# adaLN-modulated transformer block: LayerNorm, attention, block-quantised FFN, residuals

A Trainium2 kernel in raw Bass, and a series of changes to it. Each change is traced through the code, then its result is given.

The kernel processes 16 batches in 8 pairs, with each engine's stream built by `run_pipeline`, so that one body of 16 slots computes first-pass scores for batch b + 1, softmax and values for batch b, and the projection, second norm and FFN for b - 1 and b - 2. SP moves data, replicates Q and K and places the row maxima; Pool normalises, modulates and quantises; ScalarE evacuates PSUM and takes exponentials; DVE takes maxima and statistics and adds residuals; PE does every matmul and transpose. Q and K are split into high and low float32r parts, and the maximum is folded into a second score matmul as two extra rows. Buffers such as x_early, ps_pre, ps_o and bffn_b are reused from one batch or pair to the next. Nothing but explicit semaphore counts, most of them built by `after`, and the order of each engine's own stream keeps writers and readers apart.

## The inputs

The reference program's inputs, by name, type and shape:

~~~text
L0_attn_x: float32 [16, 256, 128]
L0_attn_W_qkv: float32 [128, 384]
L0_attn_b_qkv: float32 [384]
L0_attn_W_out: float32 [128, 128]
L0_attn_b_out: float32 [128]
L0_ffn_weight: float32 [128, 128]
L0_ffn_bias: float32 [128]
L0_c: float32 [16, 128]
L0_wmod: float32 [128, 768]
~~~

## The kernel

This version passes the check below.

~~~python
from contextlib import ExitStack
import concourse.bass as bass
from concourse import mybir
F32 = mybir.dt.float32
F32R = mybir.dt.float32r
FP8 = mybir.dt.float8e4
ALU = mybir.AluOpType
ACT = mybir.ActivationFunctionType
AX_X = mybir.AxisListType.X
P = 128
NB = 16
T = 256
QT = T // P
E = 128
H = 16
D = E // H
NPAIR = NB // 2
TP = 2 * T
BLK = 32
NBLK = QT * E // BLK
FP6_MAX = 7.5
SUB = 64.0
SCALE_FLOOR = 1e-30
LN_EPS = 1e-5
HALF = H // 2
GROUPS = [(0, 3), (3, 3), (6, 2), (8, 3), (11, 3), (14, 2)]
GROUP_OF = [g for g, (_, n) in enumerate(GROUPS) for _ in range(n)]
PLACE_OF = [i for _, n in GROUPS for i in range(n)]
ROWS = 96
NREP = 11
P1_BANK = [0, 1, 2] * 5 + [1]
P1_BACK = [next(k for k in range(1, 17) if P1_BANK[(s - k) % 16] == P1_BANK[s]) for s in range(16)]
P2_HEAD = [8 * (u // 8) + 2 * (u % 4) + (u % 8) // 4 for u in range(16)]
def adaln_block(nc, x, w_qkv, b_qkv, w_out, b_out, w_ffn, b_ffn, cond, w_mod, out):
    mod_rows_dram = nc.dram_tensor("mod_rows_dram", [NB, 4 * E], F32, kind="Internal").ap()
    with ExitStack() as ctx:
        def sb(name, shape, dt=F32):
            return ctx.enter_context(nc.sbuf_tensor(name, shape, dt))
        def ps(name, shape):
            return ctx.enter_context(nc.psum_tensor(name, shape, F32))
        def sem(name):
            return ctx.enter_context(nc.semaphore(name))
        ident = sb("ident", [P, P])
        wqkv_sb = sb("wqkv_sb", [P, 3 * E])
        bqkv_col = sb("bqkv_col", [P, 3])
        wout_raw = sb("wout_raw", [P, E])
        wout_sc = sb("wout_sc", [P, E])
        bout_bc = sb("bout_bc", [P, E])
        bffn_bc = sb("bffn_bc", [P, E])
        bv_bc = sb("bv_bc", [P, E])
        attn_bias = sb("attn_bias", [P, E])
        c_sb = sb("c_sb", [NB, E])
        c_exp = sb("c_exp", [NB, E])
        c_den = sb("c_den", [NB, E])
        c_sig = sb("c_sig", [NB, E])
        c_silu = sb("c_silu", [NB, E])
        cT = sb("cT", [P, NB])
        wmod_sb = sb("wmod_sb", [P, 6 * E])
        shiftT = sb("shiftT", [P, NB])
        scaleT = sb("scaleT", [P, NB])
        rows_raw = sb("rows_raw", [NB, 4, E])
        rows_mag = sb("rows_mag", [NB, 4, E])
        mod_rows = sb("mod_rows", [NB, 4, E])
        wf_sb = sb("wf_sb", [P, E])
        wf_amax = sb("wf_amax", [P, E // BLK])
        wf_sc = sb("wf_sc", [P, E // BLK])
        wf_rs = sb("wf_rs", [P, E // BLK])
        wf_q = sb("wf_q", [P, E], FP8)
        wf_d = sb("wf_d", [P, E])
        wfT = sb("wfT", [P, E])
        ones_bc = sb("ones_bc", [P, P])
        ones_row = sb("ones_row", [2, TP], F32R)
        minus_half = sb("minus_half", [P, 4])
        minus_one = sb("minus_one", [P, 4])
        eps_t = sb("eps_t", [P, 4])
        x_early = sb("x_early", [P, 2, QT, E])
        st1 = sb("st1", [P, 4, 6])
        mv1 = sb("mv1", [P, 4, 2])
        ve1 = sb("ve1", [P, 4])
        nm1 = sb("nm1", [P, 4])
        rstd1 = sb("rstd1", [P, 4])
        xhat = sb("xhat", [P, 4, E])
        hT = sb("hT", [P, 2, TP])
        qk_full_sb = sb("qk_full_sb", [P, 2, TP])
        qk_parts = sb("qk_parts", [P, 2, 2, 4, TP], F32R)
        q_pad = sb("q_pad", [P, 2, H, 2, T], F32R)
        k_rep = sb("k_rep", [P, 2, len(GROUPS), 2, T], F32R)
        v_aug = sb("v_aug", [P, 2, QT * (H // 2), 3, 2 * D])
        neg_max = sb("neg_max", [P, 2, QT, HALF])
        max_parts = sb("max_parts", [P, QT, P], F32R)
        maxT = sb("maxT", [16, 2, T], F32R)
        probs = sb("probs", [P, 2, 4, TP])
        rows_sign, rows_sgn2, rows_neg, rows_abs = (
            probs[0:NB, 1, i, :].rearrange("b (a n) -> b a n", a=4) for i in range(4))
        oT = sb("oT", [P, TP])
        inv_den = sb("inv_den", [P, QT, H])
        o_norm = sb("o_norm", [P, QT, E])
        onT = sb("onT", [P, T])
        modb = sb("modb", [P, 2, 4, E])
        x_late = sb("x_late", [P, 2, QT, E])
        wout_b = sb("wout_b", [P, 2, E])
        bias_b = sb("bias_b", [P, E])
        x_res = sb("x_res", [P, 2, QT, E])
        x1 = sb("x1", [P, QT, E])
        st2 = sb("st2", [P, QT, 6])
        mv2 = sb("mv2", [P, QT, 2])
        ve2 = sb("ve2", [P, QT])
        nm2 = sb("nm2", [P, QT])
        rstd2 = sb("rstd2", [P, QT])
        xh2 = sb("xh2", [P, QT, E])
        xm2 = sb("xm2", [P, QT, E])
        h2 = sb("h2", [P, QT, E])
        amax = sb("amax", [P, NBLK])
        sc64 = sb("sc64", [P, NBLK])
        rs64 = sb("rs64", [P, NBLK])
        hq = sb("hq", [P, QT, E], FP8)
        hd = sb("hd", [P, QT, E])
        hdT = sb("hdT", [P, T])
        wf_b = sb("wf_b", [P, E])
        bffn_b = sb("bffn_b", [P, E])
        x1b = sb("x1b", [P, QT, E])
        out_sb = sb("out_sb", [P, QT, E])
        ps_p1 = ps("ps_p1", [P, 3, 512])
        ps_p2 = ps("ps_p2", [P, 2, 512])
        ps_o = ps("ps_o", [P, 512])
        ps_post = ps("ps_post", [P, 512])
        ps_pre = ps("ps_pre", [P, 512])
        c_loaded = sem("c_loaded")
        weights_loaded = sem("weights_loaded")
        ident_zero = sem("ident_zero")
        ident_ready = sem("ident_ready")
        ones_ready = sem("ones_ready")
        ones_placed = sem("ones_placed")
        cexp_ready = sem("cexp_ready")
        dve_setup = sem("dve_setup")
        silu_ready = sem("silu_ready")
        cT_full = sem("cT_full")
        cT_ready = sem("cT_ready")
        mod_full = sem("mod_full")
        modT_ready = sem("modT_ready")
        rows_ready = sem("rows_ready")
        rows_stored = sem("rows_stored")
        wfd_ready = sem("wfd_ready")
        bv_ready = sem("bv_ready")
        const_full = sem("const_full")
        const_ready = sem("const_ready")
        pads_dve = sem("pads_dve")
        pads_act = sem("pads_act")
        pads_pool = sem("pads_pool")
        x_early_in = sem("x_early_in")
        x_late_in = sem("x_late_in")
        modb_in = [sem("modb_in0"), sem("modb_in1")]
        st1_done = sem("st1_done")
        stats1_ready = sem("stats1_ready")
        norm1_steps = sem("norm1_steps")
        xhat_ready = sem("xhat_ready")
        xT_full = sem("xT_full")
        hT_saved = sem("hT_saved")
        q_full = sem("q_full")
        q_saved = sem("q_saved")
        k_full = sem("k_full")
        k_saved = sem("k_saved")
        low_ready = sem("low_ready")
        parts_copied = sem("parts_copied")
        laid_out = [sem("laid_out0"), sem("laid_out1")]
        v_full = sem("v_full")
        v_saved = sem("v_saved")
        p1_full = sem("p1_full")
        max_done = sem("max_done")
        max_high = sem("max_high")
        max_split = sem("max_split")
        maxT_full = sem("maxT_full")
        maxT_saved = sem("maxT_saved")
        max_placed = [sem("max_placed0"), sem("max_placed1")]
        p2_full = sem("p2_full")
        exp_done = sem("exp_done")
        pv_done = sem("pv_done")
        oT_saved = sem("oT_saved")
        o_full = sem("o_full")
        den_ready = sem("den_ready")
        o_ready = sem("o_ready")
        onT_full = sem("onT_full")
        onT_saved = sem("onT_saved")
        bias_b_ready = sem("bias_b_ready")
        wout_b_ready = sem("wout_b_ready")
        x_res_ready = sem("x_res_ready")
        y_full = sem("y_full")
        x1_ready = sem("x1_ready")
        st2_done = sem("st2_done")
        stats2_ready = sem("stats2_ready")
        norm2_steps = sem("norm2_steps")
        h2_ready = sem("h2_ready")
        amax_ready = sem("amax_ready")
        sc_ready = sem("sc_ready")
        scales_ready = sem("scales_ready")
        hq_ready = sem("hq_ready")
        hd_ready = sem("hd_ready")
        hdT_full = sem("hdT_full")
        hdT_saved = sem("hdT_saved")
        wf_b_ready = sem("wf_b_ready")
        bffn_b_ready = sem("bffn_b_ready")
        x1b_ready = sem("x1b_ready")
        f_full = sem("f_full")
        out_ready = sem("out_ready")
        out_stored = sem("out_stored")
        def has_batch(b):
            return not isinstance(b, int) or 0 <= b < NB
        def has_pair(p):
            return not isinstance(p, int) or 0 <= p < NPAIR
        def after(batches, per=1, extra=0, total=NB):
            value = per * batches + extra if extra else per * batches
            return min(value, per * total) if isinstance(batches, int) else value
        def wait(eng, *needs):
            needs = [(s, n) for s, n in needs if not isinstance(n, int) or n > 0]
            needs = [(s, n if isinstance(n, int) else eng.to_reg(n)) for s, n in needs]
            for s, n in needs:
                eng.wait_ge(s, n)
        def wait_apart(eng, *needs):
            needs = [(s, n if isinstance(n, int) else eng.to_reg(n)) for s, n in needs]
            if not all(isinstance(n, int) for _, n in needs):
                eng.wait_ge(bv_ready, 1)
            wait(eng, *needs)
        def run_pipeline(eng, pair_step):
            for p in range(-2, NPAIR + 1):
                pair_step(p, 2 * p, p % 2)
        x_tok = x.rearrange("b (p t) e -> p b t e", t=QT)
        out_tok = out.rearrange("b (p t) e -> p b t e", t=QT)
        block = ctx.enter_context(nc.Block())
        @block.sync
        def _(sp):
            sp.dma_start(c_sb[:, :], cond).then_inc(c_loaded, 16)
            sp.dma_start(x_early[:, :, :, :], x_tok[:, 0:2]).then_inc(x_early_in, 16)
            for dst, src in ((wmod_sb[:, :], w_mod), (wqkv_sb[:, :], w_qkv), (wout_raw[:, :], w_out),
                             (wf_sb[:, :], w_ffn)):
                sp.dma_start(dst, src).then_inc(weights_loaded, 16)
            for t in range(3):
                sp.dma_start(bqkv_col[:, t:t + 1], b_qkv[t * E:(t + 1) * E].rearrange("(p a) -> p a", a=1)
                             ).then_inc(weights_loaded, 16)
            for dst, src in ((bout_bc, b_out), (bffn_bc, b_ffn)):
                sp.dma_start(dst[:, :], src.rearrange("(a n) -> a n", a=1).to_broadcast([P, E])
                             ).then_inc(weights_loaded, 16)
            sp.wait_ge(ones_ready, 1)
            sp.dma_start(k_rep[ROWS:ROWS + 2, :, :, :, :].bitcast(F32).rearrange("r a g e t -> r (a g) (e t)"),
                         ones_row[:, :].bitcast(F32).unsqueeze(1).to_broadcast([2, 2 * len(GROUPS), TP])
                         ).then_inc(ones_placed, 16)
            def lay_out(p, par, half, first, last):
                jobs = [(GROUPS[g][0], GROUPS[g][1], g) for g in range(3 * half, 3 * half + 3)]
                jobs = [j for h0, n, g in jobs for j in [(1, h0, n, g)] + [(0, h0 + i, 1, i) for i in range(n)]]
                for kind, h0, n, at in jobs[first:last]:
                    src = qk_parts[D * h0:D * (h0 + n), par, kind, :, :].bitcast(F32)
                    if kind:
                        dst = k_rep[0:32 * n, par, at, :, :]
                    else:
                        dst = q_pad[32 * at:32 * at + 32, par, h0, :, :]
                    sp.dma_start(dst.bitcast(F32), src).then_inc(laid_out[half], 16)
            def place_max(b, par, e, half):
                wait(sp, (maxT_saved, after(b, 2, half + 1)))
                sp.dma_start(q_pad[ROWS:ROWS + 2, par, HALF * half:HALF * half + HALF, e, :].bitcast(F32),
                             maxT[:, half, :].bitcast(F32)).then_inc(max_placed[half], 16)
            def load_modb(b, e):
                wait(sp, (h2_ready, after(b - 1)), (wf_b_ready, after(b - 1)), (bffn_b_ready, after(b - 1)))
                sp.dma_start(modb[:, e, :, :].rearrange("p a n -> p (a n)"),
                             mod_rows_dram[bass.ds(b, 1), :].to_broadcast([P, 4 * E])).then_inc(modb_in[e], 16)
            def store(b):
                wait(sp, (out_ready, after(b + 1)))
                sp.dma_start(out_tok[:, bass.ds(b, 1)].rearrange("p a t e -> p (a t) e"), out_sb[:, :, :]
                             ).then_inc(out_stored, 16)
            def pair_step(p, b0, par):
                if isinstance(p, int) and p == 0:
                    sp.wait_ge(rows_stored, 16)
                if has_pair(p + 2) and not (isinstance(p, int) and p == -2):
                    wait(sp, (xhat_ready, after(p + 2, total=NPAIR)))
                    sp.dma_start(x_early[:, :, :, :], x_tok[:, bass.ds(2 * p + 4, 2)]).then_inc(x_early_in, 16)
                if has_batch(b0):
                    load_modb(b0, 0)
                if has_pair(p + 1):
                    wait(sp, (parts_copied, after(p + 2, 32, total=NPAIR)), (p2_full, after(b0, 16)))
                    if isinstance(p, int) and p == -1:
                        sp.wait_ge(pads_dve, 1)
                        sp.wait_ge(pads_act, 1)
                        sp.wait_ge(pads_pool, 5)
                    lay_out(p + 1, 1 - par, 0, 0, 4)
                if has_batch(b0):
                    place_max(b0, par, 0, 1)
                if has_pair(p + 1):
                    lay_out(p + 1, 1 - par, 0, 4, NREP)
                if has_batch(b0 - 2):
                    store(b0 - 2)
                if has_pair(p + 1):
                    lay_out(p + 1, 1 - par, 1, 0, 3)
                if has_batch(b0 + 1):
                    place_max(b0 + 1, par, 1, 0)
                if has_pair(p + 1):
                    lay_out(p + 1, 1 - par, 1, 3, 8)
                if has_batch(b0 + 1):
                    load_modb(b0 + 1, 1)
                if has_pair(p + 1):
                    lay_out(p + 1, 1 - par, 1, 8, NREP)
                if has_batch(b0 + 1):
                    place_max(b0 + 1, par, 1, 1)
                if has_batch(b0 - 1):
                    store(b0 - 1)
                if has_pair(p + 2):
                    wait(sp, (q_saved, after(p + 3, 2, total=NPAIR)), (low_ready, after(p + 2, 2, 1, NPAIR)))
                    sp.dma_start(qk_parts[:, par, 0, 2:4, :].bitcast(F32), qk_parts[:, par, 0, 0:2, :].bitcast(F32)
                                 ).then_inc(parts_copied, 16)
                if has_pair(p + 1):
                    wait(sp, (x_res_ready, after(b0 + 2)))
                    sp.dma_start(x_late[:, :, :, :], x_tok[:, bass.ds(b0 + 2, 2)]).then_inc(x_late_in, 16)
                if has_pair(p + 2):
                    wait(sp, (k_saved, after(p + 3, 2, total=NPAIR)), (low_ready, after(p + 3, 2, total=NPAIR)))
                    sp.dma_start(qk_parts[:, par, 1, 1:4:2, :].bitcast(F32), qk_parts[:, par, 1, 0:3:2, :].bitcast(F32)
                                 ).then_inc(parts_copied, 16)
                if has_batch(b0 + 2):
                    place_max(b0 + 2, 1 - par, 0, 0)
            sp.wait_ge(rows_ready, 1)
            sp.dma_start(mod_rows_dram, mod_rows[:, :, :].rearrange("b a n -> b (a n)")).then_inc(rows_stored, 16)
            run_pipeline(sp, pair_step)
            sp.wait_ge(out_stored, 16 * NB)
        @block.gpsimd
        def _(pool):
            pool.memset(ident[:, :], 0.0).then_inc(ident_zero, 1)
            pool.wait_ge(ident_zero, 1)
            pool.affine_select(out=ident[:, :], in_=ident[:, :], compare_op=ALU.not_equal, fill=1.0, base=0,
                               pattern=[[-1, P]], channel_multiplier=1).then_inc(ident_ready, 1)
            pool.memset(ones_row[:, :].bitcast(F32), 1.0).then_inc(ones_ready, 1)
            pool.memset(minus_half[:, :], -0.5).then_inc(pads_pool, 1)
            pool.memset(minus_one[:, :], -1.0).then_inc(pads_pool, 1)
            pool.memset(eps_t[:, :], LN_EPS).then_inc(pads_pool, 1)
            pool.memset(max_parts[:, :, :].bitcast(F32), 0.0).then_inc(pads_pool, 1)
            pool.memset(q_pad[:, 1, :, :, :].bitcast(F32), 0.0).then_inc(pads_pool, 1)
            def norm_steps(mv, ve, nm, rstd, steps, n, base):
                pool.tensor_tensor(ve[:, 0:n], mv[:, :, 1], eps_t[:, 0:n], ALU.add).then_inc(steps, 1)
                pool.tensor_tensor(nm[:, 0:n], mv[:, :, 0], minus_one[:, 0:n], ALU.mult).then_inc(steps, 1)
                wait(pool, (steps, base(2)))
                pool.tensor_tensor(rstd[:, 0:n], ve[:, 0:n], minus_half[:, 0:n], ALU.pow).then_inc(steps, 1)
                wait_apart(pool, (steps, base(3)))
            def split_max(b, half):
                wait_apart(pool, (max_done, after(b, 16, 8 * half + 8)), (maxT_full, after(b, 2, half)))
                pool.tensor_copy(max_parts[:, :, 0:HALF], neg_max[:, half, :, :]).then_inc(max_high, 1)
                wait(pool, (max_high, after(b, 2, half + 1)))
                pool.tensor_tensor(max_parts[:, :, HALF:2 * HALF], neg_max[:, half, :, :],
                                   max_parts[:, :, 0:HALF].bitcast(F32), ALU.subtract).then_inc(max_split, 1)
            def normalise1(p):
                wait(pool, (stats1_ready, after(p + 1, total=NPAIR)), (xT_full, after(p, total=NPAIR)))
                norm_steps(mv1, ve1, nm1, rstd1, norm1_steps, 4, lambda k: after(p, 3, k, NPAIR))
                for n in range(4):
                    ins = pool.tensor_scalar(xhat[:, n, :], x_early[:, n // 2, n % 2, :], nm1[:, n:n + 1],
                                             rstd1[:, n:n + 1], ALU.add, ALU.mult)
                ins.then_inc(xhat_ready, 1)
            def low_part(p, par, kind, saved):
                wait(pool, (saved, after(p + 1, 2, total=NPAIR)))
                pool.tensor_tensor(qk_parts[:, par, kind, 1 + kind, :], qk_full_sb[:, kind, :],
                                   qk_parts[:, par, kind, 0, :].bitcast(F32), ALU.subtract).then_inc(low_ready, 1)
            def modulate2(b, e):
                wait(pool, (stats2_ready, after(b + 1)))
                norm_steps(mv2, ve2, nm2, rstd2, norm2_steps, QT, lambda k: after(b, 5, k))
                for n in range(QT):
                    ins = pool.tensor_scalar(xh2[:, n, :], x1[:, n, :], nm2[:, n:n + 1], rstd2[:, n:n + 1],
                                             ALU.add, ALU.mult)
                ins.then_inc(norm2_steps, 1)
                wait(pool, (norm2_steps, after(b, 5, 4)))
                pool.tensor_tensor(xm2[:, :, :], xh2[:, :, :], modb[:, e, 2:3, :].to_broadcast([P, QT, E]), ALU.mult
                                   ).then_inc(norm2_steps, 1)
                wait(pool, (norm2_steps, after(b, 5, 5)))
                pool.tensor_tensor(h2[:, :, :], xm2[:, :, :], modb[:, e, 1:2, :].to_broadcast([P, QT, E]), ALU.add
                                   ).then_inc(h2_ready, 1)
            def quantise(b):
                blocks = lambda t: t[:, :, :].rearrange("p t (k n) -> p (t k) n", n=BLK)
                wait_apart(pool, (scales_ready, after(b + 1)), (hdT_full, after(b)))
                pool.tensor_tensor(blocks(hq), blocks(h2), rs64[:, :].unsqueeze(2).to_broadcast([P, NBLK, BLK]),
                                   ALU.mult, saturate=False).then_inc(hq_ready, 1)
                wait_apart(pool, (hq_ready, after(b + 1)))
                pool.tensor_tensor(blocks(hd), blocks(hq), sc64[:, :].unsqueeze(2).to_broadcast([P, NBLK, BLK]),
                                   ALU.mult).then_inc(hd_ready, 1)
            def ffn_weights(b, e):
                wait(pool, (f_full, after(b)), (x1b_ready, after(b)))
                pool.tensor_tensor(wf_b[:, :], wfT[:, :], modb[:, e, 3, :], ALU.mult).then_inc(wf_b_ready, 1)
                pool.tensor_tensor(bffn_b[:, :], bffn_bc[:, :], modb[:, e, 3, :], ALU.mult).then_inc(bffn_b_ready, 1)
            def residual2(b):
                wait(pool, (bffn_b_ready, after(b + 1)), (out_ready, after(b)))
                pool.tensor_tensor(x1b[:, :, :], x1[:, :, :], bffn_b[:, :].unsqueeze(1).to_broadcast([P, QT, E]),
                                   ALU.add).then_inc(x1b_ready, 1)
            def attn_weights(b, p, e):
                wait(pool, (modb_in[e], after(p + 1, 16, total=NPAIR)), (y_full, after(b - 1)))
                pool.tensor_tensor(wout_b[:, e, :], wout_sc[:, :], modb[:, e, 0, :], ALU.mult
                                   ).then_inc(wout_b_ready, 1)
                pool.tensor_tensor(bias_b[:, :], attn_bias[:, :], modb[:, e, 0, :], ALU.mult
                                   ).then_inc(bias_b_ready, 1)
                wait(pool, (bias_b_ready, after(b + 1)), (x_late_in, after(p + 1, 16, total=NPAIR)),
                     (x1_ready, after(b - 1)))
                pool.tensor_tensor(x_res[:, e, :, :], x_late[:, e, :, :],
                                   bias_b[:, :].unsqueeze(1).to_broadcast([P, QT, E]), ALU.add
                                   ).then_inc(x_res_ready, 1)
            def pair_step(p, b0, par):
                for e in range(2):
                    b = b0 + e
                    if isinstance(b, int) and b == 0:
                        pool.wait_ge(const_ready, 1)
                    if has_batch(b):
                        split_max(b, 1)
                    if has_batch(b):
                        attn_weights(b, p, e)
                    if e == 0 and has_pair(p + 2):
                        normalise1(p + 2)
                    if has_batch(b - 1):
                        ffn_weights(b - 1, 1 - e)
                    if e == 1 and has_pair(p + 2):
                        low_part(p + 2, par, 0, q_saved)
                    if has_batch(b + 1):
                        split_max(b + 1, 0)
                    if has_batch(b - 1):
                        modulate2(b - 1, 1 - e)
                    if e == 1 and has_pair(p + 2):
                        low_part(p + 2, par, 1, k_saved)
                    if has_batch(b - 1):
                        quantise(b - 1)
                        residual2(b - 1)
            pool.wait_ge(pads_pool, 5)
            run_pipeline(pool, pair_step)
        @block.scalar
        def _(act):
            act.wait_ge(c_loaded, 16)
            act.activation(c_exp[:, :], c_sb[:, :], ACT.Exp, scale=-1.0).then_inc(cexp_ready, 1)
            act.wait_ge(ident_ready, 1)
            act.activation(q_pad[:, 0, HALF:H, :, :].rearrange("p h e t -> p h (e t)"),
                           ident[:, 0:1].unsqueeze(2).to_broadcast([P, HALF, TP]), ACT.Copy, scale=0.0
                           ).then_inc(pads_act, 1)
            act.wait_ge(modT_ready, 1)
            act.wait_ge(weights_loaded, 16 * 9)
            def save_hT(p, b0, par):
                for e in range(2):
                    wait(act, (xT_full, after(p + 1, total=NPAIR)), (v_full, after(2 * p - 2)))
                    col = bass.ds(2 * p + e, 1)
                    act.activation(hT[:, par, e * T:(e + 1) * T], ps_pre[:, e * T:(e + 1) * T], ACT.Identity,
                                   scale=scaleT[:, col], bias=shiftT[:, col]).then_inc(hT_saved, 1)
            def save_qk(p, par, kind, full, saved):
                wait(act, (full, after(p + 1, total=NPAIR)), (low_ready, after(p, 2, total=NPAIR)),
                     (laid_out[0], after(p - 1, 16 * NREP, total=NPAIR)),
                     (laid_out[1], after(p - 1, 16 * NREP, total=NPAIR)))
                bias = bqkv_col[:, kind:kind + 1]
                act.activation(qk_full_sb[:, kind, :], ps_pre[:, :], ACT.Identity, bias=bias).then_inc(saved, 1)
                act.activation(qk_parts[:, par, kind, 0, :], ps_pre[:, :], ACT.Identity, bias=bias).then_inc(saved, 1)
            def save_v(b, e):
                wait(act, (v_full, after(b + 1)), (pv_done, after(b - 1, 4)))
                act.activation(v_aug[:, e, :, 0:3:2, 0:D],
                               ps_pre[:, 0:T].rearrange("p (n r d) -> p n r d", r=2, d=D), ACT.Copy
                               ).then_inc(v_saved, 1)
            def save_maxT(b, half):
                wait(act, (maxT_full, after(b, 2, half + 1)), (max_placed[half], after(b, 16)))
                act.activation(maxT[:, half, :], ps_pre[0:16, 0:T], ACT.Copy).then_inc(maxT_saved, 1)
            def exponentials(b, u):
                v = u // 4
                needs = [(p2_full, after(b, 16, u + 1))]
                if u % 4 == 0:
                    needs.append((pv_done, after(b, 4, v - 1)))
                wait(act, *needs)
                act.activation(probs[:, v % 2, u % 4, :], ps_p2[:, u % 2, :], ACT.Exp).then_inc(exp_done, 1)
            def save(b, full, reader, dst, src, saved, per=1):
                wait(act, (full, after(b + 1, per)), (reader, after(b)))
                act.activation(dst, src, ACT.Copy).then_inc(saved, 1)
            def pair_step(p, b0, par):
                for e in range(2):
                    b = b0 + e
                    for s in range(16):
                        if has_batch(b):
                            exponentials(b, s)
                        if s == 0 and has_batch(b - 2):
                            save(b - 2, hdT_full, f_full, hdT[:, :], ps_post[:, 0:T], hdT_saved)
                        if s == 1 and has_batch(b - 1):
                            save(b - 1, pv_done, o_full, oT[:, :], ps_o[:, :], oT_saved, 4)
                        if s == 2 and has_batch(b):
                            save_maxT(b, 1)
                        if s == 4 and has_batch(b + 1):
                            save_v(b + 1, 1 - e)
                        if s == 5 and has_batch(b - 1):
                            save(b - 1, onT_full, y_full, onT[:, :], ps_post[:, 0:T], onT_saved)
                        if s == 5 and e == 1 and has_pair(p + 2):
                            save_qk(p + 2, par, 0, q_full, q_saved)
                        if s == 8 and e == 1 and has_pair(p + 2):
                            save_qk(p + 2, par, 1, k_full, k_saved)
                        if s == 11 and has_batch(b + 1):
                            save_maxT(b + 1, 0)
                        if s == 14 and e == 0 and has_pair(p + 2):
                            save_hT(p + 2, b0, par)
            run_pipeline(act, pair_step)
        @block.vector
        def _(dve):
            done = [0]
            def step(ins):
                done[0] += 1
                ins.then_inc(dve_setup, 1)
                return done[0]
            dve.wait_ge(cexp_ready, 1)
            n = step(dve.tensor_scalar(c_den[:, :], c_exp[:, :], 1.0, None, ALU.add))
            dve.wait_ge(dve_setup, n)
            n = step(dve.reciprocal(c_sig[:, :], c_den[:, :]))
            dve.wait_ge(dve_setup, n)
            dve.tensor_tensor(c_silu[:, :], c_sb[:, :], c_sig[:, :], ALU.mult).then_inc(silu_ready, 1)
            def stats1(p):
                wait(dve, (x_early_in, after(p + 1, 16, total=NPAIR)), (xhat_ready, after(p, total=NPAIR)))
                for n in range(4):
                    ins = dve.bn_stats(st1[:, n, :], x_early[:, n // 2, n % 2, :])
                ins.then_inc(st1_done, 1)
                wait_apart(dve, (st1_done, after(p + 1, total=NPAIR)))
                for n in range(4):
                    ins = dve.bn_aggr(mv1[:, n, :], st1[:, n, :])
                ins.then_inc(stats1_ready, 1)
            stats1(0)
            dve.wait_ge(cT_full, 1)
            dve.tensor_copy(cT[:, :], ps_pre[:, 0:NB]).then_inc(cT_ready, 1)
            dve.wait_ge(mod_full, 1)
            dve.tensor_copy(shiftT[:, :], ps_post[:, 0:NB])
            dve.tensor_scalar(scaleT[:, :], ps_post[:, NB:2 * NB], 1.0, None, ALU.add).then_inc(modT_ready, 1)
            rows_full = ps_o[0:NB, :].rearrange("b (a n) -> b a n", a=4)
            n = step(dve.tensor_copy(rows_raw[:, :, :], rows_full))
            dve.wait_ge(dve_setup, n)
            step(dve.tensor_scalar(rows_sign[:, :, :], rows_raw[:, :, :], 0.0, 2.0, ALU.is_ge, ALU.mult))
            step(dve.tensor_scalar(rows_neg[:, :, :], rows_raw[:, :, :], -1.0, None, ALU.mult))
            dve.tensor_copy(mod_rows[:, 1, :], rows_raw[:, 1, :])
            dve.tensor_scalar(mod_rows[:, 2, :], rows_raw[:, 2, :], 1.0, None, ALU.add)
            dve.wait_ge(dve_setup, done[0])
            step(dve.tensor_scalar(rows_sgn2[:, :, :], rows_sign[:, :, :], 1.0, None, ALU.subtract))
            n = step(dve.tensor_tensor(rows_abs[:, :, :], rows_raw[:, :, :], rows_neg[:, :, :], ALU.max))
            dve.wait_ge(dve_setup, n)
            n = step(dve.tensor_scalar(rows_mag[:, :, :], rows_abs[:, :, :], 0.25, None, ALU.max))
            dve.wait_ge(dve_setup, n)
            dve.tensor_tensor(mod_rows[:, 0:4:3, :], rows_sgn2[:, 0:4:3, :], rows_mag[:, 0:4:3, :], ALU.mult
                              ).then_inc(rows_ready, 1)
            dve.memset(q_pad[:, 0, 0:HALF, :, :].bitcast(F32), 0.0)
            dve.memset(k_rep[64:96, :, 2:len(GROUPS):3, :, :].bitcast(F32), 0.0)
            dve.memset(v_aug[:, :, :, 0:3:2, D:2 * D], 1.0)
            dve.memset(v_aug[:, :, :, 1, :], 0.0).then_inc(pads_dve, 1)
            dve.wait_ge(weights_loaded, 16 * 9)
            wblk = lambda t: t[:, :].rearrange("p (k n) -> p k n", n=BLK)
            spread = lambda t: t[:, :].unsqueeze(2).to_broadcast([P, E // BLK, BLK])
            n = step(dve.tensor_reduce(wf_amax[:, :], wblk(wf_sb), AX_X, ALU.max, apply_absolute_value=True))
            dve.wait_ge(dve_setup, n)
            n = step(dve.tensor_scalar(wf_sc[:, :], wf_amax[:, :], SUB / FP6_MAX, SUB * SCALE_FLOOR, ALU.mult, ALU.max))
            dve.wait_ge(dve_setup, n)
            n = step(dve.reciprocal(wf_rs[:, :], wf_sc[:, :]))
            dve.wait_ge(dve_setup, n)
            n = step(dve.tensor_tensor(wblk(wf_q), wblk(wf_sb), spread(wf_rs), ALU.mult, saturate=False))
            dve.wait_ge(dve_setup, n)
            dve.tensor_tensor(wblk(wf_d), wblk(wf_q), spread(wf_sc), ALU.mult).then_inc(wfd_ready, 1)
            n = step(dve.memset(ones_bc[:, :], 1.0))
            dve.tensor_scalar(wout_sc[:, :], wout_raw[:, :], float(E) ** -0.5, None, ALU.mult)
            dve.wait_ge(dve_setup, n)
            dve.tensor_scalar(bv_bc[:, :], ones_bc[:, :], bqkv_col[:, 2:3], None, ALU.mult
                              ).then_inc(bv_ready, 1)
            dve.wait_ge(const_full, 1)
            dve.tensor_copy(wfT[:, :], ps_p1[:, 0, 0:E])
            dve.tensor_tensor(attn_bias[:, :], ps_p1[:, 1, 0:E], bout_bc[:, :], ALU.add).then_inc(const_ready, 1)
            def maxima(b, h):
                half = h // HALF
                needs = [(p1_full, after(b, 16, h + 1))]
                if h % HALF == 0:
                    needs.append((max_split, after(b - 1, 2, half + 1)))
                wait(dve, *needs)
                dve.tensor_reduce(neg_max[:, half, :, h % HALF],
                                  ps_p1[:, P1_BANK[h], :].rearrange("p (q k) -> p q k", q=QT), AX_X, ALU.max,
                                  negate=True).then_inc(max_done, 1)
            def heads_out(t):
                return t.rearrange("p (t h c) -> p t h c", t=QT, c=2 * D)
            def invert(b):
                wait(dve, (o_full, after(b + 1)))
                dve.reciprocal(inv_den[:, :, :], heads_out(ps_o[:, :])[:, :, :, D]).then_inc(den_ready, 1)
            def normalise(b):
                wait(dve, (den_ready, after(b + 1)), (onT_full, after(b)))
                dve.tensor_tensor(o_norm[:, :, :].rearrange("p t (h d) -> p (t h) d", d=D),
                                  ps_o[:, :].rearrange("p (n c) -> p n c", c=2 * D)[:, :, 0:D],
                                  inv_den[:, :, :].rearrange("p t h -> p (t h)").unsqueeze(2)
                                  .to_broadcast([P, QT * H, D]), ALU.mult).then_inc(o_ready, 1)
            def residual1(b, e):
                wait(dve, (y_full, after(b + 1)), (x_res_ready, after(b + 1)), (x1b_ready, after(b)))
                dve.tensor_tensor(x1[:, :, :], ps_post[:, 0:T].rearrange("p (t e) -> p t e", t=QT), x_res[:, e, :, :],
                                  ALU.add).then_inc(x1_ready, 1)
                wait(dve, (x1_ready, after(b + 1)))
                for n in range(QT):
                    ins = dve.bn_stats(st2[:, n, :], x1[:, n, :])
                ins.then_inc(st2_done, 1)
            def stats2(b):
                wait_apart(dve, (st2_done, after(b + 1)))
                for n in range(QT):
                    ins = dve.bn_aggr(mv2[:, n, :], st2[:, n, :])
                ins.then_inc(stats2_ready, 1)
            def block_max(b):
                wait(dve, (h2_ready, after(b + 1)), (hd_ready, after(b)))
                dve.tensor_reduce(amax[:, :], h2[:, :, :].rearrange("p t (k n) -> p (t k) n", n=BLK), AX_X, ALU.max,
                                  apply_absolute_value=True).then_inc(amax_ready, 1)
            def block_scale(b):
                wait(dve, (amax_ready, after(b + 1)))
                dve.tensor_scalar(sc64[:, :], amax[:, :], SUB / FP6_MAX, SUB * SCALE_FLOOR, ALU.mult, ALU.max
                                  ).then_inc(sc_ready, 1)
            def block_inverse(b):
                wait(dve, (sc_ready, after(b + 1)))
                dve.reciprocal(rs64[:, :], sc64[:, :]).then_inc(scales_ready, 1)
            def finish(b):
                wait(dve, (f_full, after(b + 1)), (x1b_ready, after(b + 1)), (out_stored, after(b, 16)))
                dve.tensor_tensor(out_sb[:, :, :], ps_post[:, 0:T].rearrange("p (t e) -> p t e", t=QT),
                                  x1b[:, :, :], ALU.add).then_inc(out_ready, 1)
            def pair_step(p, b0, par):
                for e in range(2):
                    b = b0 + e
                    for s in range(16):
                        if has_batch(b + 1):
                            maxima(b + 1, s)
                        if s == 2 and has_batch(b - 2):
                            finish(b - 2)
                        if s == 3 and has_batch(b - 1):
                            invert(b - 1)
                            normalise(b - 1)
                        if s == 6 and has_batch(b - 1):
                            residual1(b - 1, 1 - e)
                            stats2(b - 1)
                        if s == 4 and e == 0 and has_pair(p + 2) and not (isinstance(p, int) and p == -2):
                            stats1(p + 2)
                        if s == 12 and has_batch(b - 1):
                            block_max(b - 1)
                            block_scale(b - 1)
                            block_inverse(b - 1)
            run_pipeline(dve, pair_step)
        @block.tensor
        def _(pe):
            pe.wait_ge(ident_ready, 1)
            pe.wait_ge(silu_ready, 1)
            pe.transpose(ps_pre[:, 0:NB], c_silu[:, :], ident[0:NB, 0:NB]).then_inc(cT_full, 1)
            pe.wait_ge(cT_ready, 1)
            pe.wait_ge(weights_loaded, 16 * 9)
            for n in range(2):
                pe.matmul(ps_post[:, n * NB:(n + 1) * NB], wmod_sb[:, n * E:(n + 1) * E], cT[:, :],
                          start=True, stop=True)
            pe.matmul(ps_o[0:NB, :], cT[:, :], wmod_sb[:, 2 * E:6 * E], start=True, stop=True).then_inc(mod_full, 1)
            pe.wait_ge(bv_ready, 1)
            pe.wait_ge(wfd_ready, 1)
            pe.transpose(ps_p1[:, 0, 0:E], wf_d[:, :], ident[:, :])
            pe.matmul(ps_p1[:, 1, 0:E], bv_bc[:, :], wout_sc[:, :], start=True, stop=True).then_inc(const_full, 1)
            def scores1(b, p, par, e, h):
                half, g = h // HALF, GROUP_OF[h]
                needs = [(max_done, after(b, 16, h - P1_BACK[h] + 1))]
                if h % HALF == 0:
                    needs.append((laid_out[half], after(p + 1, 16 * NREP, total=NPAIR)))
                wait(pe, *needs)
                for t in range(QT):
                    ins = pe.matmul(ps_p1[:, P1_BANK[h], t * T:(t + 1) * T],
                                    q_pad[0:ROWS, par, h, e, t * P:(t + 1) * P], k_rep[0:ROWS, par, g, e, :],
                                    start=True, stop=True)
                ins.then_inc(p1_full, 1)
            def scores2(b, par, e, u):
                h = P2_HEAD[u]
                g = GROUP_OF[h]
                needs = [(exp_done, after(b, 16, u - 1))]
                if u % HALF == 0:
                    needs.append((max_placed[u // HALF], after(b + 1, 16)))
                wait(pe, *needs)
                for t in range(QT):
                    ins = pe.matmul(ps_p2[:, u % 2, t * T:(t + 1) * T],
                                    k_rep[0:ROWS + 2, par, g, e, t * P:(t + 1) * P], q_pad[0:ROWS + 2, par, h, e, :],
                                    start=True, stop=True)
                ins.then_inc(p2_full, 1)
            def values(b, e, v):
                half, r = v // 2, v % 2
                needs = [(exp_done, after(b, 16, 4 * v + 4))]
                if v == 0:
                    needs += [(v_saved, after(b + 1)), (o_ready, after(b))]
                wait(pe, *needs)
                for t in range(QT):
                    for j in range(4):
                        at = v_aug[:, e, t * (H // 2) + 4 * half + j, :, :].rearrange("p c d -> p (c d)")
                        ins = pe.matmul(ps_o[32 * j:32 * j + 32, half * T:(half + 1) * T],
                                        at[:, 2 * D * r:2 * D * r + 32], probs[:, v % 2, j, t * T:(t + 1) * T],
                                        start=(r == 0 and t == 0), stop=(r == 1 and t == QT - 1))
                ins.then_inc(pv_done, 1)
            def transpose_x(p, b):
                wait(pe, (xhat_ready, after(p + 1, total=NPAIR)), (maxT_saved, after(b + 1, 2, 1)))
                for n in range(4):
                    ins = pe.transpose(ps_pre[:, n * P:(n + 1) * P], xhat[:, n, :], ident[:, :])
                ins.then_inc(xT_full, 1)
            def project_v(b, pairs, par, e):
                wait(pe, (hT_saved, after(pairs, 2, total=NPAIR)), (maxT_saved, after(b, 2)))
                for t in range(QT):
                    ins = pe.matmul(ps_pre[:, t * P:(t + 1) * P], hT[:, par, e * T + t * P:e * T + (t + 1) * P],
                                    wqkv_sb[:, 2 * E:3 * E], start=True, stop=True)
                ins.then_inc(v_full, 1)
            def project_qk(p, par, kind, full, *before):
                wait(pe, (hT_saved, after(p + 1, 2, total=NPAIR)), *before)
                pe.matmul(ps_pre[:, :], wqkv_sb[:, kind * E:(kind + 1) * E], hT[:, par, :], start=True, stop=True
                          ).then_inc(full, 1)
            def transpose_max(b, half, *before):
                wait(pe, (max_split, after(b, 2, half + 1)), *before)
                for t in range(QT):
                    ins = pe.transpose(ps_pre[:, t * P:(t + 1) * P], max_parts[:, t, :].bitcast(F32), ident[:, :])
                ins.then_inc(maxT_full, 1)
            def transpose_o(b):
                wait(pe, (oT_saved, after(b + 1)))
                for t in range(QT):
                    for half in range(2):
                        ins = pe.transpose(ps_o[:, t * T + half * P:t * T + (half + 1) * P],
                                           oT[:, half * T + t * P:half * T + (t + 1) * P], ident[:, :])
                ins.then_inc(o_full, 1)
            def transpose_norm(b):
                wait(pe, (o_ready, after(b + 1)), (out_ready, after(b)))
                for t in range(QT):
                    ins = pe.transpose(ps_post[:, t * P:(t + 1) * P], o_norm[:, t, :], ident[:, :])
                ins.then_inc(onT_full, 1)
            def project_out(b, e):
                wait(pe, (onT_saved, after(b + 1)), (wout_b_ready, after(b + 1)))
                for t in range(QT):
                    ins = pe.matmul(ps_post[:, t * P:(t + 1) * P], onT[:, t * P:(t + 1) * P], wout_b[:, e, :],
                                    start=True, stop=True)
                ins.then_inc(y_full, 1)
            def transpose_hd(b):
                wait(pe, (hd_ready, after(b + 1)), (x1_ready, after(b + 1)))
                for t in range(QT):
                    ins = pe.transpose(ps_post[:, t * P:(t + 1) * P], hd[:, t, :], ident[:, :])
                ins.then_inc(hdT_full, 1)
            def linear(b):
                wait(pe, (hdT_saved, after(b + 1)), (wf_b_ready, after(b + 1)))
                for t in range(QT):
                    ins = pe.matmul(ps_post[:, t * P:(t + 1) * P], hdT[:, t * P:(t + 1) * P], wf_b[:, :],
                                    start=True, stop=True)
                ins.then_inc(f_full, 1)
            def pair_step(p, b0, par):
                for e in range(2):
                    b = b0 + e
                    pnext, parnext = (p, par) if e == 0 else (p + 1, 1 - par)
                    if isinstance(b, int) and b == -1:
                        pe.wait_ge(const_ready, 1)
                        pe.wait_ge(rows_ready, 1)
                    if isinstance(b, int) and b == 0:
                        pe.wait_ge(ones_placed, 16)
                    for s in range(16):
                        if has_batch(b + 1):
                            scores1(b + 1, pnext, parnext, 1 - e, s)
                        if has_batch(b):
                            scores2(b, par, e, s)
                        if s == 0 and has_batch(b - 2):
                            transpose_hd(b - 2)
                        if s == 1 and has_batch(b - 1):
                            values(b - 1, 1 - e, 3)
                        if s == 2 and has_batch(b):
                            transpose_max(b, 1, (hT_saved, after(p + 2 + e, 2, total=NPAIR)),
                                          (maxT_saved, after(b, 2, 1)))
                        if s == 2 and has_batch(b - 2):
                            linear(b - 2)
                        if s == 3 and has_batch(b - 1):
                            transpose_o(b - 1)
                        if s == 4 and has_batch(b + 1):
                            project_v(b + 1, p + 2 + e, parnext, 1 - e)
                        if s == 5 and has_batch(b - 1):
                            transpose_norm(b - 1)
                        if s == 5 and e == 1 and has_pair(p + 2):
                            project_qk(p + 2, par, 0, q_full, (v_saved, after(b + 2)))
                        if s == 6 and has_batch(b - 1):
                            project_out(b - 1, 1 - e)
                        if s == 7 and has_batch(b):
                            values(b, e, 0)
                        if s == 8 and e == 1 and has_pair(p + 2):
                            project_qk(p + 2, par, 1, k_full, (q_saved, after(p + 3, 2, total=NPAIR)))
                        if s == 9 and has_batch(b):
                            values(b, e, 1)
                        if s == 11 and has_batch(b + 1):
                            transpose_max(b + 1, 0, (k_saved, after(p + 2 + e, 2, total=NPAIR)),
                                          (maxT_saved, after(b + 1, 2)), (v_saved, after(b + 2)))
                        if s == 13 and has_batch(b):
                            values(b, e, 2)
                        if s == 14 and e == 0 and has_pair(p + 2):
                            transpose_x(p + 2, b)
            run_pipeline(pe, pair_step)
_INS = ['L0_attn_x', 'L0_attn_W_qkv', 'L0_attn_b_qkv', 'L0_attn_W_out', 'L0_attn_b_out', 'L0_ffn_weight',
        'L0_ffn_bias', 'L0_c', 'L0_wmod']
_OUTS = [((16, 256, 128), 'float32')]
def kernel(**inputs):
    import numpy as _np
    import concourse.bacc as _bacc
    from concourse import mybir as _mybir
    from concourse.bass_utils import run_bass_kernel_spmd as _run
    nc = _bacc.Bacc("TRN2", target_bir_lowering=False, num_devices=1)
    arrays, args = {}, []
    for name in _INS:
        a = _np.ascontiguousarray(inputs[name])
        arrays[f"in_{name}_dram"] = a
        args.append(nc.dram_tensor(f"in_{name}_dram", a.shape, _mybir.dt.from_np(a.dtype), kind="ExternalInput").ap())
    for i, (shape, dtype) in enumerate(_OUTS):
        dt = _mybir.dt.from_np(_np.dtype(dtype))
        args.append(nc.dram_tensor(f"out_{i}_dram", shape, dt, kind="ExternalOutput").ap())
    adaln_block(nc, *args)
    r = _run(nc, [arrays], core_ids=[0])
    got = tuple(r.results[0][f"out_{i}_dram"] for i in range(len(_OUTS)))
    return got[0]
~~~

## The check

Each version is built for the chip and then run in the instruction-level simulator with its race detector on. The run must end, and the outputs must be finite and agree with the reference within bounds. A version can fail by a data race (a PSUM bank conflict among them), a semaphore race, a deadlock, NaN or inf, wrong values, a read of memory that it has not written, or a refusal by the build. The simulator fills memory that was never written with NaN and refuses most reads of bytes that still belong to an earlier tile.

## Change 1, to the kernel above

~~~diff
--- before.py
+++ after.py
@@ -268,9 +268,6 @@
             def pair_step(p, b0, par):
                 if isinstance(p, int) and p == 0:
                     sp.wait_ge(rows_stored, 16)
-                if has_pair(p + 2) and not (isinstance(p, int) and p == -2):
-                    wait(sp, (xhat_ready, after(p + 2, total=NPAIR)))
-                    sp.dma_start(x_early[:, :, :, :], x_tok[:, bass.ds(2 * p + 4, 2)]).then_inc(x_early_in, 16)
                 if has_batch(b0):
                     load_modb(b0, 0)
                 if has_pair(p + 1):
@@ -286,6 +283,9 @@
                     lay_out(p + 1, 1 - par, 0, 4, NREP)
                 if has_batch(b0 - 2):
                     store(b0 - 2)
+                if has_pair(p + 3):
+                    wait(sp, (xhat_ready, after(p + 3, total=NPAIR)))
+                    sp.dma_start(x_early[:, :, :, :], x_tok[:, bass.ds(2 * p + 6, 2)]).then_inc(x_early_in, 16)
                 if has_pair(p + 1):
                     lay_out(p + 1, 1 - par, 1, 0, 3)
                 if has_batch(b0 + 1):
@@ -399,10 +399,10 @@
                         pool.wait_ge(const_ready, 1)
                     if has_batch(b):
                         split_max(b, 1)
+                    if e == 0 and has_pair(p + 2):
+                        normalise1(p + 2)
                     if has_batch(b):
                         attn_weights(b, p, e)
-                    if e == 0 and has_pair(p + 2):
-                        normalise1(p + 2)
                     if has_batch(b - 1):
                         ffn_weights(b - 1, 1 - e)
                     if e == 1 and has_pair(p + 2):
@@ -613,8 +613,8 @@
                         if s == 6 and has_batch(b - 1):
                             residual1(b - 1, 1 - e)
                             stats2(b - 1)
-                        if s == 4 and e == 0 and has_pair(p + 2) and not (isinstance(p, int) and p == -2):
-                            stats1(p + 2)
+                        if s == 9 and e == 1 and has_pair(p + 3):
+                            stats1(p + 3)
                         if s == 12 and has_batch(b - 1):
                             block_max(b - 1)
                             block_scale(b - 1)
~~~

The change moves the x_early load and stats1 one pair earlier, to later points of the preceding pair step, and runs normalise1 before attn_weights. Two things are to be checked: whether each x_early load starts only after stats1 and normalise1 have read the previous pair, and whether the waits on xhat_ready, x_early_in and stats1_ready among SP, Pool and DVE form no cycle.

The load of pair q now stands in SP's step p = q - 3, for q = 1 to 7, and waits for xhat_ready q. That count is raised by the last tensor_scalar of normalise1(q - 1), Pool's final read of x_early. normalise1(q - 1) had itself waited for stats1_ready q, which follows st1_done q, raised on the fourth bn_stats. Both readers of pair q - 1 are therefore done before the load starts. The load takes x_early_in from 16q to 16(q + 1), the count stats1(q) awaits.

In step p, normalise1(p + 2) waits for stats1_ready p + 3 and xT_full p + 2. These come from step p - 1, or for p = -2 from the stats1(0) ahead of the loop. SP's load of pair p + 3 needs that normalise1, stats1(p + 3) at e = 1, slot 9 needs the load, and normalise1(p + 3) in step p + 1 needs that stats1. Ahead of the load, SP's place_max and store(b0 - 2) need slot 2 events of e = 0, before DVE's slot 9. Every wait points backwards.

Verdict: it passes the check.

Result: the version passed the check.

## Change 2, on top of change 1

~~~diff
--- before.py
+++ after.py
@@ -374,7 +374,7 @@
                 pool.tensor_tensor(blocks(hd), blocks(hq), sc64[:, :].unsqueeze(2).to_broadcast([P, NBLK, BLK]),
                                    ALU.mult).then_inc(hd_ready, 1)
             def ffn_weights(b, e):
-                wait(pool, (f_full, after(b)), (x1b_ready, after(b)))
+                wait(pool, (f_full, after(b)))
                 pool.tensor_tensor(wf_b[:, :], wfT[:, :], modb[:, e, 3, :], ALU.mult).then_inc(wf_b_ready, 1)
                 pool.tensor_tensor(bffn_b[:, :], bffn_bc[:, :], modb[:, e, 3, :], ALU.mult).then_inc(bffn_b_ready, 1)
             def residual2(b):
~~~

The change removes the x1b_ready wait from ffn_weights, which then waits on f_full alone before writing wf_b and bffn_b. Two things are to be checked: whether residual2's read of bffn_b for one batch is ordered before ffn_weights writes bffn_b for the next, and whether linear has finished reading wf_b before ffn_weights rewrites it.

residual2(b - 1) ends Pool's body for b: it reads bffn_b and raises x1b_ready. ffn_weights(b) rewrites bffn_b in the next body, behind `wait(pool, (f_full, after(b)))`. For b up to 14, split_max(b + 1, 1) lies between them, and its max_high wait is on a Pool copy issued after residual2. For b = 15 the next body is b = 16, where `has_batch(b)` is false, so ffn_weights(15) directly follows residual2(14). f_full 15 comes from linear(14), which rests on hdT_saved 15, transpose_hd(14) and hd_ready 15. That last count is quantise(14)'s final operation, one Pool instruction ahead of residual2(14). No wait covers residual2(14)'s read, so the write of bffn_b races with it.

wf_b is safe: f_full rises on linear's last matmul, and matmuls complete in program order. The GPSIMD page of the Trainium skill says each core serves the same 16 partitions of every instruction and finishes its share before starting the next. By that account a chip would keep this read ahead of the write; the race detector still asks for a wait.

Verdict: it fails with a data race.

Result: the version failed with a data race.

~~~text
RaceCondition: Single-core race (core 0)
WRITE(bffn_b) without proper synchronization with prior op READ(bffn_b) which is Pool instruction #377, but this WRITE is only synchronized with Pool instructions through #376.
Prior Instruction I-1251 :  PL TensorTensor wait:S[out_ready]>=14 out=[dt.float32@x1b_set:[[256, 128], [1, 256]]] in=[dt.float32@x1_set:[[256, 128], [1, 256]], dt.float32@bffn_b_set:[[128, 128], [0, 2], [1, 128]]] op=AluOpType.add  update:S[x1b_ready]++1
Current Instruction I-1254 :  PL TensorTensor out=[dt.float32@bffn_b_set:[[128, 128], [1, 128]]] in=[dt.float32@bffn_bc_set:[[128, 128], [1, 128]], dt.float32@modb_set+896:[[1024, 128], [1, 128]]] op=AluOpType.mult  update:S[bffn_b_ready]++1
~~~

## Change 3, to the kernel above

~~~diff
--- before.py
+++ after.py
@@ -662,7 +662,7 @@
                 half, r = v // 2, v % 2
                 needs = [(exp_done, after(b, 16, 4 * v + 4))]
                 if v == 0:
-                    needs += [(v_saved, after(b + 1)), (o_ready, after(b))]
+                    needs += [(v_saved, after(b + 1)), (oT_saved, after(b))]
                 wait(pe, *needs)
                 for t in range(QT):
                     for j in range(4):
@@ -672,7 +672,7 @@
                                         start=(r == 0 and t == 0), stop=(r == 1 and t == QT - 1))
                 ins.then_inc(pv_done, 1)
             def transpose_x(p, b):
-                wait(pe, (xhat_ready, after(p + 1, total=NPAIR)), (maxT_saved, after(b + 1, 2, 1)))
+                wait(pe, (xhat_ready, after(p + 1, total=NPAIR)), (maxT_saved, after(b, 2, 1)))
                 for n in range(4):
                     ins = pe.transpose(ps_pre[:, n * P:(n + 1) * P], xhat[:, n, :], ident[:, :])
                 ins.then_inc(xT_full, 1)
~~~

The change makes values wait on oT_saved instead of o_ready before its first write, and lowers the maxT_saved count that transpose_x waits for by two. Two things are to be checked: whether invert and normalise have finished reading ps_o for batch b - 1 before values(b, e, 0) writes it, and whether save_maxT(b + 1, 0) has read ps_pre before transpose_x overwrites it.

For batch b - 1, invert and normalise read ps_o on DVE. normalise waits for invert's den_ready b, and its completion raises o_ready to b. On PE, in the body for b, slot 5 runs transpose_norm(b - 1), which waits for `(o_ready, after(b + 1))`, here b. values(b, e, 0) comes at slot 7 of the same stream, so PE has already passed o_ready b before its first matmul into ps_o. For b = 0 there is no earlier batch.

transpose_x runs at slot 14 with e = 0 and overwrites ps_pre. save_maxT(b + 1, 0) reads ps_pre at ScalarE's slot 11 and raises maxT_saved to 2b + 3, while the new wait asks for 2b + 1. Just ahead of transpose_x, scores2(b, 14) waits for exp_done 16b + 13, which includes exponentials(b, 12). ScalarE issues that at slot 12, after the save, and the Trainium skill's PSUM page calls its queue strict FIFO. So ps_pre has been read. This covers b = 0 to 10; for b = -4 and -2 the old and new counts are negative and are dropped.

Verdict: it passes the check.

Result: the version passed the check.
